# Flamingo-style block: cross-attention, mixture of experts, sixteen-head attention, gated feed-forward

A Trainium2 kernel in raw Bass, and a series of changes to it. Each change is traced through the code, then its result is given.

The kernel carries 1024 tokens through a first cross-attention, a mixture of experts in eight groups, sixteen-head attention over two 512-token halves, and a gated feed-forward. Each engine runs its own program inside one block, and counted semaphores are all that orders them across engines. Most matrix products are split by `three` into high and low parts: the scalar engine usually writes the high part, and the vector or pool engine the low part. Eight PSUM banks are reused by hand from phase to phase, so a bank passes from a matmul to the scalar read, then to the vector read, then to the next matmul through counts such as pmm, p_hi and p_lo. `all_heads` walks 32 head steps; `BACK` and `TURN` weave the residuals, layer norms and transposes of the neighbouring blocks into particular steps.

## The inputs

The reference program's inputs, by name, type and shape:

~~~text
x: float32 [4, 256, 256]
ctx_1024: float32 [4, 256, 128]
g_xattn: float32 [2]
g_ffn: float32 [2]
L0_xattn_Wq: float32 [128, 128]
L0_xattn_bq: float32 [128]
L0_xattn_Wk: float32 [128, 128]
L0_xattn_bk: float32 [128]
L0_ffn_gate_weight: float32 [32, 256]
L0_ffn_gate_up_proj: float32 [32, 192, 256]
L0_ffn_down_proj: float32 [32, 256, 96]
L1_xattn_Wq: float32 [256, 2048]
L1_xattn_Wk: float32 [128, 2048]
L1_xattn_Wv: float32 [128, 2048]
L1_xattn_Wo: float32 [2048, 256]
L1_xattn_gq: float32 [128]
L1_xattn_gk: float32 [128]
L1_ffn_gate_w: float32 [704, 256]
L1_ffn_up_w: float32 [704, 256]
L1_ffn_down_w: float32 [256, 704]
L1_ffn_gate_s: float32 [704]
L1_ffn_up_s: float32 [704]
L1_ffn_down_s: float32 [256]
~~~

## The kernel

This version passes the check below. Parts that the changes do not touch are left out, as marked.

~~~python
from contextlib import ExitStack
import concourse.bass as bass
from concourse import mybir
P = 128
BATCH, SEQ, DIM, CDIM = 4, 256, 256, 128
TOK = BATCH * SEQ
TILES = TOK // P
HALF = 512
HTILES = HALF // P
KT = DIM // P
OT_ = DIM // P
EXPERTS, TOPK, INTER = 32, 8, 96
THRESHOLD = 0.8
GROUP = 4
GROUPS = EXPERTS // GROUP
PARTS = INTER // 32
MW = 3 * DIM
HEADS, HD = 16, 128
FF = 704
FFT = FF // P
FFR = FF - FFT * P
EPS = 1e-5
# ... lines 23 to 26 left out
ALU = mybir.AluOpType
ACT = mybir.ActivationFunctionType
AX = mybir.AxisListType
BQ, BK, GQ, GK, DS, GS = 0, 1, 2, 3, 4, 6
US = GS + FFT
TAIL = US + FFT
NCOLS = TAIL + 1
class Signal:
    def __init__(self, sem):
        self.sem, self.n = sem, 0
    def on(self, ins, by=1):
        ins.then_inc(self.sem, by)
        self.n += by
        return self.n
def flamingo(nc, x_d, ctxn_d, ctxT_d, w0_d, cols_d, tailg_d, tailu_d, gates_d, gw_d, moe_d,
             wq_d, wk_d, wv_d, wo_d, wff_d, w2t_d, out_d, comb_d):
    ctx = ExitStack()
    with ctx:
# ... lines 45 to 58 left out
        def sem(name):
            return ctx.enter_context(nc.semaphore(name))
        bank = [ctx.enter_context(nc.psum_tensor(f"bank{i}", [P, 512], F32)) for i in range(8)]
# ... lines 62 to 64 left out
        OT = [place(f"OT{h}", [P, OT_, HALF], at=lnat + h * 4096) for h in range(2)]
# ... lines 66 to 95 left out
        R = top[0]
# ... lines 97 to 99 left out
        A = place("A", [P, TILES, SEQ], at=phat + 16384)
        AT = place("AT", [P, BATCH, 2, SEQ], at=phat + 24576)
# ... lines 102 to 125 left out
        CE = place("CE", [P, GROUPS, TOK], at=phat)
# ... lines 127 to 137 left out
        def put3(name, shape, dt=F32):
            t = place(name, shape, dt, at=a3[0])
            a3[0] = ends[name]
            return t
# ... lines 142 to 166 left out
        WFT = 2 * FFT + 1 + FFT
# ... lines 168 to 172 left out
        S = {}
        def signal(name):
            if name not in S:
                S[name] = Signal(sem(name))
            return S[name]
        NIT = GROUPS * PARTS
# ... lines 179 to 211 left out
        def f32(ap):
            return ap.bitcast(F32)
        def three(mm, out, wh_, wl_, mhi, mlo, start, stop):
            mm(out, wl_, mhi, start=start, stop=False, skip_group_check=True)
            mm(out, wh_, mhi, start=False, stop=False, skip_group_check=True)
            return mm(out, wh_, mlo, start=False, stop=stop, skip_group_check=True)
        def apart(engine, sem_, value):
            engine.wait_ge(sem_, value)
        def tile_cols(i, n=P):
            return slice(i * n, (i + 1) * n)
        LAST = 2 * HEADS - 1
        def all_heads(engine, step):
            for h in range(2):
                for N in ((0, 1), (HEADS, HEADS + 1))[h]:
                    step(N % HEADS, h, N % 2, N)
                with engine.Fori(1, HEADS // 2 - 2) as pair:
                    for par in range(2):
                        step(2 * pair + par, h, par, None)
                for N in range(h * HEADS + HEADS - 4, (h + 1) * HEADS):
                    step(N % HEADS, h, N % 2, N)
        def ahead(n, h, d):
            N = n + h * HEADS + d
            return (N % HEADS, N // HEADS, N) if isinstance(n, int) else (n + d, h, N)
        BACK = {HEADS - 4: (1, 0), HEADS - 3: (1, 1), 2 * HEADS - 4: (2, 0), 2 * HEADS - 3: (2, 1)}
        TURN = {HEADS - 2: (3, 0), HEADS - 1: (3, 1), 2 * HEADS - 2: (4, 0), 2 * HEADS - 1: (4, 1)}
        PIECE = 384
        HPB = (4, 5, 6, 7, 4, 5, 7, 7)
        block = ctx.enter_context(nc.Block())
        @block.sync
        def _(sp):
            sp.dma_start(ctxT[:], ctxT_d).then_inc(ld_ctxT, 16)
            sp.dma_start(w0[:], w0_d).then_inc(ld_ctxT, 16)
            sp.dma_start(cols[:, 0:TAIL], cols_d).then_inc(ld_small, 16)
            sp.dma_start(cols[0:FFR, TAIL:NCOLS], tailg_d).then_inc(ld_small, 16)
            sp.dma_start(cols[FFR:2 * FFR, TAIL:NCOLS], tailu_d).then_inc(ld_small, 16)
            sp.dma_start(gates[:], gates_d.partition_broadcast(P)).then_inc(ld_small, 16)
            for h in range(2):
                c = slice(h * HTILES, (h + 1) * HTILES)
                sp.dma_start(x[:, c, :], x_d.rearrange("(t p) d -> p t d", p=P)[:, c, :]).then_inc(ld_x[h], 16)
                c = tile_cols(h, HEADS * HD // 2)
# ... lines 252 to 254 left out
            def load_expert_tile(m, t, first):
                if not first:
                    apart(sp, ld_x[0], 16)
                    sp.wait_ge(w_lo, (m - 1) * PARTS + t + 1)
                sp.dma_start(wraw[t][:], moe_d[bass.ts(m * PARTS + t, P), :]).then_inc(w_ld[t], 16)
# ... lines 260 to 266 left out
            def load_combine(m):
                src = comb_d[bass.ds(m * GROUP, GROUP), :].unsqueeze(1).broadcast_to([GROUP, 32, TOK])
                sp.dma_start(CE[:, bass.ds(m, 1), :].rearrange("p a b -> p (a b)"), src).then_inc(ce_ld, 16)
# ... lines 270 to 276 left out
            def load_wq(n, N):
                if not (isinstance(N, int) and N == 0):
                    apart(sp, ld_x[0], 16)
                    sp.wait_ge(wq_s, N)
                sp.dma_start(wqraw[:], wq_d[:, bass.ts(n, KT * HD)]).then_inc(wq_ld, 16)
            def load_ph(n, N):
                if not (isinstance(N, int) and N == 0):
                    apart(sp, ld_x[0], 16)
                    sp.wait_ge(omm, N)
                for dst, src in ((phhi, PHhi), (phlo, PHlo)):
                    sp.dma_start(f32(dst[:]), f32(src[:].rearrange("p h o -> p (h o)")[:, bass.ts(n, DIM)])).then_inc(ph_ld, 16)
            def head_loads(n, h, par, at):
# ... lines 289 to 291 left out
                if at == 0:
                    sp.wait_ge(p_lo, 4)
                load_ph(n, n + h * HEADS)
                if at == 1:
                    sp.wait_ge(p_lo, 8)
                if h == 0 and at is None:
                    c = bass.ts(n - 2, PIECE)
# ... lines 299 to 312 left out
        def _(pool):
# ... lines 314 to 316 left out
            nc.gpsimd.memset(zeros[:].bitcast(F32), 0.0).then_inc(const, 1)
            pool.wait_ge(pch, 1)
            nc.gpsimd.affine_select(out=ident[:], in_=ident[:], compare_op=ALU.not_equal, fill=1.0, base=0,
                                    pattern=[[-1, P]], channel_multiplier=1).then_inc(const, 1)
            pool.wait_ge(csp_a, 1)
            nc.gpsimd.tensor_tensor(ctxTlo[:], ctxT[:], f32(ctxThi[:]), ALU.subtract).then_inc(csp_p, 1)
            def key_weights_low(ck):
                pool.wait_ge(csp_a, ck + 2)
                c = tile_cols(ck, 512)
                nc.gpsimd.tensor_tensor(wklo[:, c], wk[:, c], f32(wkhi[:, c]), ALU.subtract).then_inc(csp_p, 1)
            for ck in range(2):
                key_weights_low(ck)
            ch = [1]
            def rstd_of(group):
                k, tt = group
                pool.wait_ge(ln_var, k + 1)
                nc.gpsimd.tensor_scalar(veps[:, tt:tt + 2], mv[:, tt:tt + 2, 1], EPS, 1.0, ALU.add, ALU.mult).then_inc(pch, 1)
                ch[0] += 1
                pool.wait_ge(pch, ch[0])
                nc.gpsimd.tensor_tensor(rstd[:, tt:tt + 2], veps[:, tt:tt + 2], mhalf[:, 0:2], ALU.pow).then_inc(ln_rstd, 1)
            for b in range(BATCH):
# ... lines 338 to 342 left out
            def split_low(it, t):
                pool.wait_ge(w_hi, it + 1)
                nc.gpsimd.tensor_tensor(wlo[t][:], wraw[t][:], f32(whi[t][:]), ALU.subtract).then_inc(w_lo, 1)
            def key_scale(m, c):
                nc.gpsimd.tensor_tensor(rk[:, bass.ds(m, 1), c * 4:(c + 1) * 4].rearrange("p a b -> p (a b)"),
                                        kss[:, bass.ds(m, 1), c * 4:(c + 1) * 4].rearrange("p a b -> p (a b)"),
                                        mhalf[:, 0:4], ALU.pow).then_inc(rk_ok, 1)
            def key_squares(m, c, first=False):
                if not first:
                    pool.wait_ge(sq_sum, m * 4 + c)
                kv = kraw[:, bass.ds(m, 1), c * 512:(c + 1) * 512].rearrange("p a b -> p (a b)")
                nc.gpsimd.tensor_tensor(ksq[:], kv, kv, ALU.mult).then_inc(sq_ok, 1)
            def moe_pool(m, last=False):
                for t in range(PARTS):
                    it = m * PARTS + t
# ... lines 358 to 361 left out
                    if not (last and t > 0):
                        split_low(it + 2, (t + 2) % PARTS)
            pool.wait_ge(xt_tr, 4)
            for t in range(2):
                split_low(t, t)
            for c in range(4):
                pool.wait_ge(k_out, 8 * c + 1)
                key_squares(0, c, first=c == 0)
                if c:
# ... lines 371 to 373 left out
            moe_pool(GROUPS - 1, last=True)
            pool.wait_ge(sq_sum, 4 * TILES)
            key_scale(TILES - 1, 3)
            for b in range(2):
                rstd_of((8 + b, 2 * b))
            pool.wait_ge(csp, 1)
            nc.gpsimd.tensor_tensor(ctxlo[:], ctxn[:], f32(ctxhi[:]), ALU.subtract).then_inc(csp, 1)
            def norm_keys(n, H, N):
                nc.gpsimd.tensor_tensor(
                    kn[:], kraw[:, H * HTILES:(H + 1) * HTILES, bass.ts(n, HD)],
                    rk[:, H * HTILES:(H + 1) * HTILES, bass.ds(n, 1)].broadcast_to([P, HTILES, HD]),
                    ALU.mult).then_inc(kn_ok, 1)
            def query_scale(N, par):
                pool.wait_ge(q_ssout, N + 1)
                nc.gpsimd.tensor_tensor(qsc[par][:], qss[:], mhalf[:, 0:HTILES], ALU.pow).then_inc(q_sc, 1)
            def softmax_norm(N, par, b):
                pool.wait_ge(s_rec, 2 * N + b + 1)
                pm = Pm[par][:, b]
                nc.gpsimd.tensor_tensor(pm, pm, prec[par][:, b, :].unsqueeze(2).broadcast_to([P, 2, SEQ]),
                                        ALU.mult).then_inc(s_norm, 1)
            def query_weights_low(N):
                pool.wait_ge(wq_h, N + 1)
                nc.gpsimd.tensor_tensor(wqlo[:].rearrange("p a b -> p (a b)"), wqraw[:],
                                        f32(wqhi[:].rearrange("p a b -> p (a b)")), ALU.subtract).then_inc(wq_s, 1)
            def head_pool(n, h, par, at):
                N = n + h * HEADS
                if at is None or at + 2 <= LAST:
                    pool.wait_ge(kt_tr, N + 2)
                    norm_keys(*ahead(n, h, 2))
                softmax_norm(N, par, 0)
                if at != LAST:
                    query_scale(N + 1, 1 - par)
                softmax_norm(N, par, 1)
                if at is None or at + 2 <= LAST:
                    query_weights_low(N + 2)
                if h == 1 and at is None:
                    pool.wait_ge(ff_hi, n - 1)
                    flat = "p a b -> p (a b)"
                    c = bass.ts(n - 2, PIECE)
                    nc.gpsimd.tensor_tensor(wflo[:].rearrange(flat)[:, c], wff[:].rearrange(flat)[:, c],
                                            f32(wfhi[:].rearrange(flat)[:, c]), ALU.subtract).then_inc(ff_lo, 1)
                if at == 2 * HEADS - 4:
                    pool.wait_ge(ff_hi, 12)
                    nc.gpsimd.tensor_tensor(wflo2[:, 0, :], wff[:, WFT - 1, :], f32(wfhi[:, WFT - 1, :]),
                                            ALU.subtract).then_inc(ff_lo, 1)
                    pool.wait_ge(ff_lo, 11)
                    r = slice(FFR, 2 * FFR)
                    nc.gpsimd.tensor_tensor(wflo2[r, 1, :], wff[r, WFT, :], f32(wfhi[r, WFT, :]),
                                            ALU.subtract).then_inc(ff_lo, 1)
                    pool.wait_ge(ff_lo, 12)
                if at in BACK:
                    k, piece = BACK[at]
                    rstd_of((8 + 2 * k + piece, (k % 2) * HTILES + 2 * piece))
            pool.wait_ge(rk_ok, 4 * TILES)
            norm_keys(0, 0, 0)
            query_weights_low(0)
            query_weights_low(1)
            query_scale(0, 0)
            pool.wait_ge(kt_tr, 1)
            norm_keys(1, 0, 1)
            all_heads(pool, head_pool)
            for i in range(2):
                rstd_of((14 + i, HTILES + 2 * i))
        @block.scalar
        def _(s):
# ... lines 439 to 442 left out
            for h in range(2):
                s.wait_ge(proj, 2 * h + 1)
                act_(q0[:, tile_cols(h, HALF)], bank[h][:], ACT.Identity, bias=cols[:, BQ:BQ + 1]).then_inc(q0_out, 1)
            act_(tg[:], gates[:], ACT.Tanh).then_inc(tgr, 1)
            def key_weights_high(ck):
                s.wait_ge(ld_k[ck // 2], 16)
                c = tile_cols(ck, 512)
                act_(wkhi[:, c], wk[:, c], ACT.Copy).then_inc(csp_a, 1)
            def keys_out(ck, tts, first):
                for tt in tts:
                    s.wait_ge(kmm, ck * TILES + tt + 1)
                    act_(kraw[:, tt, bass.ts(ck, 512)], bank[first + tt % 4][:], ACT.Copy).then_inc(k_out, 1)
# ... lines 455 to 470 left out
            def xt_high(k, banks, half, kts=range(KT)):
                for kt in kts:
                    s.wait_ge(xt_tr, 2 * k + kt + 1)
                    act_(XThi[:, kt, tile_cols(half, HALF)], bank[banks[kt]][:], ACT.Copy).then_inc(xt_hi, 1)
# ... lines 475 to 482 left out
            def activate(n2, h, free):
                s.wait_ge(g_mm, n2 + 1)
                if free:
                    s.wait_ge(h_ok, n2 - 1)
                act_(act[h][:], bank[4 + 2 * h][:], ACT.Silu).then_inc(silu, 1)
            def hidden_high(n2, h, free):
                s.wait_ge(h_ok, n2 + 1)
                if free:
                    s.wait_ge(down, n2 - 1)
                act_(hidhi[h][:], hid[h][:], ACT.Copy).then_inc(h_hi, 1)
            def split_high(it, t, m, free):
                s.wait_ge(w_ld[t], 16 * (m + 1))
                if free:
                    s.wait_ge(down, it * 2 - 4)
                act_(whi[t][:], wraw[t][:], ACT.Copy).then_inc(w_hi, 1)
            def moe_act(m, first=False, last=False):
                for t in range(PARTS):
                    it = m * PARTS + t
# ... lines 501 to 516 left out
            with s.Fori(1, GROUPS - 1) as m:
                moe_act(m)
            moe_act(GROUPS - 1, last=True)
            def block_end(k, acc, scale):
                act_(OT[k % 2][:, 0, :], bank[acc][:], ACT.Copy, scale=scale).then_inc(ot_a, 1)
            for h in range(2):
                s.wait_ge(down, 2 * NIT - 1 + h)
                block_end(h, h, tg[:, 1:2])
            def head_product_high(j):
                s.wait_ge(pmm, j + 1)
                act_(PHhi[:, 2 * j:2 * j + 2, :].rearrange("p a b -> p (a b)"), bank[HPB[j]][:], ACT.Copy).then_inc(p_hi, 1)
            for j in range(4):
                head_product_high(j)
            act_(ctxhi[:], ctxn[:], ACT.Copy).then_inc(csp, 1)
            xt_high(2, (0, 2), 0)
            def keys_high(N):
                s.wait_ge(kt_tr, N + 1)
                act_(khi[:], bank[3][:], ACT.Copy, scale=gain[:, 0:1]).then_inc(k_hi, 1)
            def query_high(N):
                s.wait_ge(q_mm, N + 1)
                act_(qhi[:], bank[2][:], ACT.Copy).then_inc(q_hi, 1)
                act_(qsq[:], bank[2][:], ACT.Square).then_inc(q_sq, 1)
            def softmax_exp(N, par, b, first):
                s.wait_ge(s_bias, 2 * N + b + 1)
                if not first:
                    s.wait_ge(pt_tr, 2 * N - 3 + b)
                for i in range(2):
                    act_(Pm[par][:, b, i, :], bank[4 + b][:, tile_cols(i, SEQ)], ACT.Exp, bias=nbias[:, b, i:i + 1],
                         scale=qsc[par][:, 2 * b + i:2 * b + i + 1], accum_out=psumr[:, b, i:i + 1]).then_inc(s_exp, 1)
            def probs_high(N, b):
                s.wait_ge(pt_tr, 2 * N + b + 1)
                act_(PThi[:, b].rearrange("p a b -> p (a b)"), bank[6 + b][:], ACT.Copy).then_inc(pt_hi, 1)
            def out_high(N):
                s.wait_ge(av, N + 1)
                act_(ohi[:], bank[3][:], ACT.Copy).then_inc(o_hi, 1)
            def head_act(n, h, par, at):
                N = n + h * HEADS
# ... lines 554 to 564 left out
                    probs_high(N - 1, 0)
                    probs_high(N - 1, 1)
                if at == HEADS + 1:
                    s.wait_ge(omm, HEADS)
                    block_end(2, 0, tg[:, 2:3])
                if at != LAST:
                    query_high(N + 1)
                softmax_exp(N, par, 1, at in (0, 1))
            keys_high(0)
            head_product_high(4)
            head_product_high(5)
            query_high(0)
            head_product_high(6)
            all_heads(s, head_act)
            out_high(LAST - 1)
            for b in range(2):
                probs_high(LAST, b)
            out_high(LAST)
            s.wait_ge(omm, 2 * HEADS)
            block_end(3, 0, tg[:, 2:3])
            def ff_act(H, i):
                k = H * (FFT + 1) + i
                G, U = 4 + 2 * (i % 2), 5 + 2 * (i % 2)
                s.wait_ge(f_g, k + 1)
                if k >= 2:
                    s.wait_ge(f_h, k - 1)
                if i < FFT:
                    act_(act[i % 2][:], bank[G][:], ACT.Silu, scale=cols[:, GS + i:GS + i + 1]).then_inc(f_silu, 1)
                else:
                    act_(act[i % 2][FFR:2 * FFR, :], bank[G][0:FFR, :], ACT.Silu,
                         scale=cols[0:FFR, TAIL:NCOLS]).then_inc(f_silu, 1)
            def ff_high(H, i):
                k = H * (FFT + 1) + i
                s.wait_ge(f_h, k + 1)
                if k >= 2:
                    s.wait_ge(f_down, k - 1)
                r = slice(0, P) if i < FFT else slice(FFR, 2 * FFR)
                act_(hidhi[i % 2][r, :], hid[i % 2][r, :], ACT.Copy).then_inc(f_hi, 1)
            for k in range(2 * (FFT + 1)):
                ff_act(k // (FFT + 1), k % (FFT + 1))
                ff_high(k // (FFT + 1), k % (FFT + 1))
                if k == 3:
                    xt_high(5, (2, 3), 1)
                if k == FFT + 1:
                    s.wait_ge(f_down, FFT + 1)
                    block_end(4, 0, dscale[:, 0:1])
            s.wait_ge(f_down, 2 * (FFT + 1))
            block_end(5, 0, dscale[:, 0:1])
        @block.vector
        def _(v):
            V = nc.vector
            ch = [0]
            def step(ins):
                ins.then_inc(vch, 1)
                ch[0] += 1
            def settle():
                v.wait_ge(vch, ch[0])
            lnk = [0]
            def ln_stats(tt):
# ... lines 624 to 629 left out
                settle()
            def ln_apply(k, tt):
                v.wait_ge(ln_rstd, k + 1)
                for t in (tt, tt + 1):
                    V.tensor_scalar(xln[:, t, :], x[:, t, :], mv[:, t, 0:1], rstd[:, t:t + 1],
                                    ALU.subtract, ALU.mult).then_inc(ln_out, 1)
            def xt_low(k, banks, half, kts=range(KT)):
                for kt in kts:
                    v.wait_ge(xt_hi, 2 * k + kt + 1)
                    c = tile_cols(half, HALF)
                    V.tensor_tensor(XTlo[:, kt, c], bank[banks[kt]][:], f32(XThi[:, kt, c]), ALU.subtract).then_inc(xt_lo, 1)
            v.wait_ge(ld_small, 64)
            step(V.scalar_tensor_tensor(out=gain[:], in0=cols[:, GQ:GQ + 1], scalar=float(HD) ** 0.5,
# ... lines 643 to 649 left out
            for b in range(BATCH):
                v.wait_ge(energy, b + 1)
                V.tensor_reduce(nmax[:, 2 * b:2 * b + 2], bank[4 + b][:].rearrange("p (i m) -> p i m", i=2), AX.X, ALU.max,
                                negate=True).then_inc(a_max, 1)
                if b:
                    ln_stats(2 * b)
# ... lines 656 to 686 left out
            def bc(ap, shape):
                return ap.unsqueeze(2).broadcast_to(shape)
# ... lines 689 to 756 left out
            def hidden_low(n2, h):
                v.wait_ge(h_hi, n2 + 1)
                V.tensor_tensor(hidlo[h][:], hid[h][:], f32(hidhi[h][:]), ALU.subtract).then_inc(h_lo, 1)
            def key_sums(m, c):
                v.wait_ge(sq_ok, m * 4 + c + 1)
                V.tensor_reduce(kst[:], ksq[:].rearrange("p (h d) -> p h d", d=HD), AX.X, ALU.add).then_inc(sq_raw, 1)
                v.wait_ge(sq_raw, m * 4 + c + 1)
                V.tensor_scalar(kss[:, bass.ds(m, 1), c * 4:(c + 1) * 4].rearrange("p a b -> p (a b)"), kst[:],
                                HD * EPS, None, ALU.add).then_inc(sq_sum, 1)
            def moe_vec(m, last=False):
                v.wait_ge(ce_ld, 16 * (m + 1))
                for t in range(PARTS):
# ... lines 769 to 778 left out
            moe_vec(GROUPS - 1, last=True)
            def block_end(k, acc, scale):
                V.tensor_scalar(OT[k % 2][:, 1, :], bank[acc][:], scale, None, ALU.mult).then_inc(ot_v, 1)
            def residual(k, i, b):
                tt = (k % 2) * HTILES + 2 * i
                v.wait_ge(ot_tr, 2 * k + i + 1)
                xb = x[:, tt:tt + 2, :].rearrange("p a b -> p (a b)")
                V.tensor_tensor(xb, bank[b][:], xb, ALU.add).then_inc(x_new, 1)
                if k < 4:
                    v.wait_ge(x_new, 4 + 2 * k + i + 1)
                    ln_stats(tt)
            def ln_half(k):
                for i in range(2):
                    ln_apply(2 * k + 4 + i, (k % 2) * HTILES + 2 * i)
            for h in range(2):
                v.wait_ge(down, 2 * NIT - 1 + h)
                block_end(h, 2 + h, tg[:, 1:2])
            def head_product_low(j):
                v.wait_ge(p_hi, j + 1)
                ph = PHhi[:, 2 * j:2 * j + 2, :].rearrange("p a b -> p (a b)")
                pl = PHlo[:, 2 * j:2 * j + 2, :].rearrange("p a b -> p (a b)")
                V.tensor_tensor(pl, bank[HPB[j]][:], f32(ph), ALU.subtract).then_inc(p_lo, 1)
            def query_weights_high(N, ld):
                v.wait_ge(wq_ld, ld)
                if not (isinstance(N, int) and N == 0):
                    v.wait_ge(q_mm, N)
                w = wqhi[:].rearrange("p a b -> p (a b)")
                V.tensor_copy(w, wqraw[:]).then_inc(wq_h, 1)
            def keys_low(N):
                v.wait_ge(k_hi, N + 1)
                V.scalar_tensor_tensor(out=klo[:], in0=bank[3][:], scalar=gain[:, 0:1], in1=f32(khi[:]),
                                       op0=ALU.mult, op1=ALU.subtract).then_inc(k_lo, 1)
            def query_low(N):
                v.wait_ge(q_sq, N + 1)
                V.tensor_tensor(qlo[:], bank[2][:], f32(qhi[:]), ALU.subtract).then_inc(q_lo, 1)
            def query_squares(N):
                v.wait_ge(q_ss, N + 1)
                V.tensor_scalar(qss[:], bank[6][:, 0:HTILES], HD * EPS, None, ALU.add).then_inc(q_ssout, 1)
            def softmax_bias(N, par, b):
                v.wait_ge(s_mm, 2 * N + b + 1)
                V.tensor_reduce(smax[:, b, :], bank[4 + b][:].rearrange("p (i m) -> p i m", i=2), AX.X,
                                ALU.max).then_inc(s_max, 1)
                v.wait_ge(s_max, 2 * N + b + 1)
                v.wait_ge(q_sc, N + 1)
                V.scalar_tensor_tensor(out=nbias[:, b, :], in0=smax[:, b, :], scalar=-1.0, in1=qsc[par][:, 2 * b:2 * b + 2],
                                       op0=ALU.mult, op1=ALU.mult).then_inc(s_bias, 1)
            def softmax_recip(N, par, b):
                v.wait_ge(s_exp, 4 * N + 2 * b + 2)
                V.reciprocal(prec[par][:, b, :], psumr[:, b, :]).then_inc(s_rec, 1)
            def probs_low(N, b):
                v.wait_ge(pt_hi, 2 * N + b + 1)
                V.tensor_tensor(PTlo[:, b].rearrange("p a b -> p (a b)"), bank[6 + b][:],
                                f32(PThi[:, b].rearrange("p a b -> p (a b)")), ALU.subtract).then_inc(pt_lo, 1)
            def out_low(N):
                v.wait_ge(o_hi, N + 1)
                V.tensor_tensor(olo[:], bank[3][:], f32(ohi[:]), ALU.subtract).then_inc(o_lo, 1)
            flat = "p a b -> p (a b)"
            def head_vec(n, h, par, at):
                N = n + h * HEADS
                if at in (HEADS - 2, LAST - 1):
                    ln_half(TURN[at][0])
                if at is None or at >= 2:
                    out_low(N - 2)
                softmax_bias(N, par, 0)
                softmax_bias(N, par, 1)
                if at != LAST:
                    keys_low(N + 1)
                if at in BACK:
                    residual(*BACK[at], 2)
                if at in TURN:
                    k, kt = TURN[at]
                    xt_low(k, (2, 2), k % 2, [kt])
                if at == 0:
                    head_product_low(7)
                else:
                    probs_low(N - 1, 0)
                    probs_low(N - 1, 1)
                softmax_recip(N, par, 0)
                if at == HEADS + 1:
                    v.wait_ge(omm, HEADS)
                    block_end(2, 1, tg[:, 2:3])
                if at != LAST:
                    query_low(N + 1)
                    query_squares(N + 1)
                if at is None or at + 2 <= LAST:
                    query_weights_high(N + 2, 16 * (N + 3))
                if h == 1 and at is None:
                    v.wait_ge(ld_ff, 16 * 12)
                    c = bass.ts(n - 2, PIECE)
                    V.tensor_copy(wfhi[:].rearrange(flat)[:, c], wff[:].rearrange(flat)[:, c]).then_inc(ff_hi, 1)
                if at == 2 * HEADS - 4:
                    V.tensor_copy(wfhi[:, WFT - 1, :], wff[:, WFT - 1, :]).then_inc(ff_hi, 1)
                    V.tensor_copy(wfhi[FFR:2 * FFR, WFT, :], wff[FFR:2 * FFR, WFT, :]).then_inc(ff_hi, 1)
                softmax_recip(N, par, 1)
            query_weights_high(0, 16)
            residual(0, 0, 0)
            residual(0, 1, 2)
            head_product_low(0)
            ln_half(2)
            for j in range(1, 4):
                head_product_low(j)
            xt_low(2, (0, 2), 0)
            keys_low(0)
            head_product_low(4)
            head_product_low(5)
            query_low(0)
            query_weights_high(1, 32)
            head_product_low(6)
            query_squares(0)
            all_heads(v, head_vec)
            out_low(LAST - 1)
            for b in range(2):
                probs_low(LAST, b)
            out_low(LAST)
            v.wait_ge(omm, 2 * HEADS)
            block_end(3, 1, tg[:, 2:3])
            def ff_vec(H, i):
                k = H * (FFT + 1) + i
                G, U = 4 + 2 * (i % 2), 5 + 2 * (i % 2)
                if i < FFT:
                    v.wait_ge(f_u, H * FFT + i + 1)
                v.wait_ge(f_silu, k + 1)
                if k >= 2:
                    v.wait_ge(f_hi, k - 1)
                if i < FFT:
                    V.scalar_tensor_tensor(out=hid[i % 2][:], in0=bank[U][:], scalar=cols[:, US + i:US + i + 1],
                                           in1=act[i % 2][:], op0=ALU.mult, op1=ALU.mult).then_inc(f_h, 1)
                else:
                    r = slice(FFR, 2 * FFR)
                    V.scalar_tensor_tensor(out=hid[i % 2][r, :], in0=bank[G][r, :], scalar=cols[r, TAIL:NCOLS],
                                           in1=act[i % 2][r, :], op0=ALU.mult, op1=ALU.mult).then_inc(f_h, 1)
                v.wait_ge(f_hi, k + 1)
                r = slice(0, P) if i < FFT else slice(FFR, 2 * FFR)
                V.tensor_tensor(hidlo[i % 2][r, :], hid[i % 2][r, :], f32(hidhi[i % 2][r, :]), ALU.subtract).then_inc(f_lo, 1)
            for k in range(2 * (FFT + 1)):
                ff_vec(k // (FFT + 1), k % (FFT + 1))
                if k == 0:
                    residual(3, 0, 2)
                    residual(3, 1, 3)
                if k == 1:
                    ln_half(5)
                if k == 3:
                    xt_low(5, (2, 3), 1)
                if k == FFT + 1:
                    v.wait_ge(f_down, FFT + 1)
                    block_end(4, 1, dscale[:, 1:2])
                if k == FFT + 3:
                    residual(4, 0, 2)
                    residual(4, 1, 3)
            v.wait_ge(f_down, 2 * (FFT + 1))
# ... lines 929 to 932 left out
        def _(pe):
            mm, tr = nc.tensor.matmul, nc.tensor.transpose
            pe.wait_ge(ld_ctxT, 32)
            for j in (0, 2, 1, 3):
                mm(bank[j][:], w0[:, tile_cols(j // 2)], ctxT[:, tile_cols(j % 2, HALF)],
                   start=True, stop=True).then_inc(proj, 1)
            for b in range(BATCH):
                pe.wait_ge(q0_out, b // 2 + 1)
# ... lines 941 to 945 left out
            def key_tiles(ck, tts, first):
                for tt in tts:
# ... lines 948 to 950 left out
                    three(mm, bank[first + tt % 4][:], ctxThi[:, c], ctxTlo[:, c], wkhi[:, bass.ts(ck, 512)],
                          wklo[:, bass.ts(ck, 512)], True, True).then_inc(kmm, 1)
            pe.wait_ge(csp_p, 2)
            key_tiles(0, range(TILES), 0)
# ... lines 955 to 979 left out
            def xt_transpose(k, banks, half, kts=range(KT)):
                pe.wait_ge(ln_out, 8 + 4 * k + 4)
                for kt in kts:
                    for i in range(HTILES):
                        ins = tr(bank[banks[kt]][:, tile_cols(i)], xln[:, half * HTILES + i, tile_cols(kt)], ident[:])
                    ins.then_inc(xt_tr, 1)
# ... lines 986 to 993 left out
            for tt in range(TILES):
                pe.wait_ge(xt_lo, 2 if tt < HTILES else 4)
                for kt in range(KT):
                    ins = three(mm, bank[0][:, tile_cols(tt, EXPERTS)], XThi[:, kt, tile_cols(tt)], XTlo[:, kt, tile_cols(tt)],
# ... lines 998 to 1030 left out
            for j in range(4):
                mm(bank[j][:], zeros[:, 0:P], zeros[:], start=True, stop=False, skip_group_check=True)
            def moe_pe(m, last=False):
                for t in range(PARTS):
                    it = m * PARTS + t
# ... lines 1036 to 1043 left out
            def block_back(k, i, b):
                pe.wait_ge(ot_a, k + 1)
                pe.wait_ge(ot_v, k + 1)
                for j in range(2):
                    for o in range(OT_):
                        ins = tr(bank[b][:, j * DIM + o * P:j * DIM + (o + 1) * P],
                                 OT[k % 2][:, o, tile_cols(2 * i + j)], ident[:])
                ins.then_inc(ot_tr, 1)
            def head_product(j):
                for i in range(2):
                    ins = mm(bank[HPB[j]][:, tile_cols(i, DIM)], wv[:, 2 * j + i, :], wo[:, 2 * j + i, :],
                             start=True, stop=True)
                ins.then_inc(pmm, 1)
            block_back(0, 0, 0)
            block_back(0, 1, 2)
            pe.wait_ge(ld_v, 32)
            pe.wait_ge(weighted, 2 * NIT)
            for j in range(4):
                head_product(j)
            pe.wait_ge(x_new, 6)
            xt_transpose(2, (0, 2), 0)
            def keys_T(N):
                pe.wait_ge(kn_ok, N + 1)
                for i in range(HTILES):
                    ins = tr(bank[3][:, tile_cols(i)], kn[:, i, :], ident[:])
                ins.then_inc(kt_tr, 1)
            def queries(N, H):
                pe.wait_ge(wq_s, N + 1)
                c = tile_cols(H, HALF)
                for kt in range(KT):
                    ins = three(mm, bank[2][:], wqhi[:, kt, :], wqlo[:, kt, :], XThi[:, kt, c], XTlo[:, kt, c],
                                kt == 0, kt == KT - 1)
                ins.then_inc(q_mm, 1)
            def query_squares(N):
                pe.wait_ge(q_sq, N + 1)
                for i in range(HTILES):
                    ins = mm(bank[6][:, i:i + 1], qsq[:, tile_cols(i)], ones[:], start=True, stop=True)
                ins.then_inc(q_ss, 1)
            def scores(N):
                pe.wait_ge(k_lo, N + 1)
                pe.wait_ge(q_lo, N + 1)
                for b in range(2):
                    if not (isinstance(N, int) and N == 0):
                        pe.wait_ge(s_exp, 4 * N - 2 + 2 * b)
                    kc = tile_cols(b, SEQ)
                    for i in range(2):
# ... lines 1090 to 1093 left out
            def at_last(N):
                return isinstance(N, int) and N == LAST
            def probs_T(N, par):
                for b in range(2):
                    pe.wait_ge(s_norm, 2 * N + b + 1)
                    if b == 0:
                        pe.wait_ge(q_ssout, 2 * HEADS if at_last(N) else N + 2)
                    if not (isinstance(N, int) and N == 0):
                        pe.wait_ge(pt_lo, 2 * N - 1 + b)
                    for j in range(2):
                        for i in range(2):
                            ins = tr(bank[6 + b][:, j * SEQ + i * P:j * SEQ + (i + 1) * P], Pm[par][:, b, i, tile_cols(j)], ident[:])
                    ins.then_inc(pt_tr, 1)
            def weighted_context(N, H):
                pe.wait_ge(k_lo, 2 * HEADS if isinstance(N, int) and N + 2 > LAST else N + 3)
                for b in range(2):
                    pe.wait_ge(pt_lo, 2 * N + b + 1)
                    for j in range(2):
                        tt = H * HTILES + 2 * b + j
                        ins = three(mm, bank[3][:, tile_cols(b, SEQ)], ctxhi[:, tt, :], ctxlo[:, tt, :],
                                    PThi[:, b, j, :], PTlo[:, b, j, :], j == 0, j == 1)
                ins.then_inc(av, 1)
            def head_output(N, last):
                pe.wait_ge(o_lo, N + 1)
                pe.wait_ge(ph_ld, 32 * (N + 1))
                for o in range(OT_):
                    ins = three(mm, bank[o][:], phhi[:, tile_cols(o)], phlo[:, tile_cols(o)], ohi[:], olo[:], False, last)
                ins.then_inc(omm, 1)
            def open_output():
                for o in range(OT_):
                    mm(bank[o][:], zeros[:, 0:P], zeros[:], start=True, stop=False, skip_group_check=True)
            def head_pe(n, h, par, at):
                N = n + h * HEADS
# ... lines 1127 to 1130 left out
                    keys_T(N + 1)
                if at not in (0, 1):
                    head_output(N - 2, at == HEADS + 1)
                if at in BACK:
                    block_back(*BACK[at], 2)
                if at in TURN:
                    k, kt = TURN[at]
                    xt_transpose(k, (2, 2), k % 2, [kt])
                if at == 0:
                    head_product(7)
                else:
                    probs_T(N - 1, 1 - par)
                if at in BACK:
                    k, piece = BACK[at]
                    pe.wait_ge(x_new, 4 + 2 * k + piece + 1)
                if at in TURN:
                    k, kt = TURN[at]
                    pe.wait_ge(xt_lo, 2 * k + kt + 1)
                if at != LAST:
                    queries(N + 1, ahead(n, h, 1)[1])
                if at != 0:
                    weighted_context(N - 1, ahead(n, h, -1)[1])
                if at != LAST:
                    query_squares(N + 1)
                if at == HEADS + 1:
                    pe.wait_ge(ot_a, 3)
                    pe.wait_ge(ot_v, 3)
                    open_output()
            pe.wait_ge(ot_a, 2)
            pe.wait_ge(ot_v, 2)
            keys_T(0)
            for j in (4, 5):
                pe.wait_ge(p_lo, j - 3)
                head_product(j)
            pe.wait_ge(xt_lo, 6)
            queries(0, 0)
            open_output()
            pe.wait_ge(p_lo, 4)
            head_product(6)
            query_squares(0)
            pe.wait_ge(csp, 2)
            pe.wait_ge(p_lo, 7)
            all_heads(pe, head_pe)
            head_output(LAST - 1, False)
            probs_T(LAST, 1)
            weighted_context(LAST, 1)
            head_output(LAST, True)
            def ff_gate_up(H, i):
                k = H * (FFT + 1) + i
                G, U = 4 + 2 * (i % 2), 5 + 2 * (i % 2)
                if k >= 2:
                    pe.wait_ge(f_h, k - 1)
                c = tile_cols(H, HALF)
                for j in range(2 if i < FFT else 1):
                    for kt in range(KT):
                        ins = three(mm, bank[(G, U)[j]][:], wfhi[:, 2 * i + j, tile_cols(kt)], wflo[:, 2 * i + j, tile_cols(kt)],
                                    XThi[:, kt, c], XTlo[:, kt, c], kt == 0, kt == KT - 1)
                    ins.then_inc((f_g, f_u)[j], 1)
            def ff_down(H, i):
                k = H * (FFT + 1) + i
                pe.wait_ge(f_lo, k + 1)
                r = slice(0, P) if i < FFT else slice(FFR, 2 * FFR)
                t = 2 * FFT + 1 + i
                for o in range(OT_):
                    low = wflo[:, t, tile_cols(o)] if i < FFT - 1 else wflo2[r, i - FFT + 1, tile_cols(o)]
                    ins = three(mm, bank[o][:], wfhi[r, t, tile_cols(o)], low,
                                hidhi[i % 2][r, :], hidlo[i % 2][r, :], i == 0, i == FFT)
                ins.then_inc(f_down, 1)
            pe.wait_ge(ff_lo, 12)
            ff_gate_up(0, 0)
            ff_gate_up(0, 1)
            pe.wait_ge(xt_lo, 10)
            block_back(3, 0, 2)
            block_back(3, 1, 3)
            for k in range(2 * (FFT + 1)):
                if k == FFT + 1:
                    pe.wait_ge(ot_a, 5)
                    pe.wait_ge(ot_v, 5)
                ff_down(k // (FFT + 1), k % (FFT + 1))
                if k + 2 < 2 * (FFT + 1):
                    if k + 2 == FFT + 1:
                        pe.wait_ge(xt_lo, 12)
                    ff_gate_up((k + 2) // (FFT + 1), (k + 2) % (FFT + 1))
                if k == 2:
# ... lines 1215 to 1221 left out
def kernel(**inputs):
# ... lines 1223 to 1226 left out
    T = np.ascontiguousarray
# ... lines 1228 to 1262 left out
    args = [nc.dram_tensor(k, v.shape, F32, kind="ExternalInput").ap() for k, v in arrays.items()]
    args.append(nc.dram_tensor("result", (TOK, DIM), F32, kind="ExternalOutput").ap())
    args.append(nc.dram_tensor("combine", (EXPERTS, TOK), F32, kind="Internal").ap())
# ... lines 1266 to 1269 left out
~~~

## The check

Each version is built for the chip and then run in the instruction-level simulator with its race detector on. The run must end, and the outputs must be finite and agree with the reference within bounds. A version can fail by a data race (a PSUM bank conflict among them), a semaphore race, a deadlock, NaN or inf, wrong values, a read of memory that it has not written, or a refusal by the build. The simulator fills memory that was never written with NaN and refuses most reads of bytes that still belong to an earlier tile.

## Change 1, to the kernel above

This one passes the check and is taken as given; a later change starts from it.

~~~diff
--- before.py
+++ after.py
@@ -235,7 +235,7 @@
         BACK = {HEADS - 4: (1, 0), HEADS - 3: (1, 1), 2 * HEADS - 4: (2, 0), 2 * HEADS - 3: (2, 1)}
         TURN = {HEADS - 2: (3, 0), HEADS - 1: (3, 1), 2 * HEADS - 2: (4, 0), 2 * HEADS - 1: (4, 1)}
         PIECE = 384
-        HPB = (4, 5, 6, 7, 4, 5, 7, 7)
+        HPB = (3, 4, 5, 6, 7, 1, 7, 7)
         block = ctx.enter_context(nc.Block())
         @block.sync
         def _(sp):
@@ -401,6 +401,9 @@
                     pool.wait_ge(kt_tr, N + 2)
                     norm_keys(*ahead(n, h, 2))
                 softmax_norm(N, par, 0)
+                if at in BACK:
+                    k, piece = BACK[at]
+                    rstd_of((8 + 2 * k + piece, (k % 2) * HTILES + 2 * piece))
                 if at != LAST:
                     query_scale(N + 1, 1 - par)
                 softmax_norm(N, par, 1)
@@ -421,9 +424,6 @@
                     nc.gpsimd.tensor_tensor(wflo2[r, 1, :], wff[r, WFT, :], f32(wfhi[r, WFT, :]),
                                             ALU.subtract).then_inc(ff_lo, 1)
                     pool.wait_ge(ff_lo, 12)
-                if at in BACK:
-                    k, piece = BACK[at]
-                    rstd_of((8 + 2 * k + piece, (k % 2) * HTILES + 2 * piece))
             pool.wait_ge(rk_ok, 4 * TILES)
             norm_keys(0, 0, 0)
             query_weights_low(0)
@@ -525,7 +525,7 @@
             def head_product_high(j):
                 s.wait_ge(pmm, j + 1)
                 act_(PHhi[:, 2 * j:2 * j + 2, :].rearrange("p a b -> p (a b)"), bank[HPB[j]][:], ACT.Copy).then_inc(p_hi, 1)
-            for j in range(4):
+            for j in range(6):
                 head_product_high(j)
             act_(ctxhi[:], ctxn[:], ACT.Copy).then_inc(csp, 1)
             xt_high(2, (0, 2), 0)
@@ -571,8 +571,6 @@
                     query_high(N + 1)
                 softmax_exp(N, par, 1, at in (0, 1))
             keys_high(0)
-            head_product_high(4)
-            head_product_high(5)
             query_high(0)
             head_product_high(6)
             all_heads(s, head_act)
@@ -580,8 +578,6 @@
             for b in range(2):
                 probs_high(LAST, b)
             out_high(LAST)
-            s.wait_ge(omm, 2 * HEADS)
-            block_end(3, 0, tg[:, 2:3])
             def ff_act(H, i):
                 k = H * (FFT + 1) + i
                 G, U = 4 + 2 * (i % 2), 5 + 2 * (i % 2)
@@ -603,6 +599,9 @@
             for k in range(2 * (FFT + 1)):
                 ff_act(k // (FFT + 1), k % (FFT + 1))
                 ff_high(k // (FFT + 1), k % (FFT + 1))
+                if k == 0:
+                    s.wait_ge(omm, 2 * HEADS)
+                    block_end(3, 0, tg[:, 2:3])
                 if k == 3:
                     xt_high(5, (2, 3), 1)
                 if k == FFT + 1:
@@ -835,16 +834,20 @@
             flat = "p a b -> p (a b)"
             def head_vec(n, h, par, at):
                 N = n + h * HEADS
-                if at in (HEADS - 2, LAST - 1):
-                    ln_half(TURN[at][0])
                 if at is None or at >= 2:
                     out_low(N - 2)
                 softmax_bias(N, par, 0)
                 softmax_bias(N, par, 1)
+                if at in TURN and TURN[at][1] == 0:
+                    k = TURN[at][0] - 2
+                    ln_apply(9 + 2 * k, (k % 2) * HTILES + 2)
                 if at != LAST:
                     keys_low(N + 1)
                 if at in BACK:
-                    residual(*BACK[at], 2)
+                    k, piece = BACK[at]
+                    residual(k, piece, 2)
+                    if piece:
+                        ln_apply(8 + 2 * k, (k % 2) * HTILES)
                 if at in TURN:
                     k, kt = TURN[at]
                     xt_low(k, (2, 2), k % 2, [kt])
@@ -875,9 +878,10 @@
             residual(0, 1, 2)
             head_product_low(0)
             ln_half(2)
-            for j in range(1, 4):
+            for j in range(1, 3):
                 head_product_low(j)
             xt_low(2, (0, 2), 0)
+            head_product_low(3)
             keys_low(0)
             head_product_low(4)
             head_product_low(5)
@@ -890,8 +894,6 @@
             for b in range(2):
                 probs_low(LAST, b)
             out_low(LAST)
-            v.wait_ge(omm, 2 * HEADS)
-            block_end(3, 1, tg[:, 2:3])
             def ff_vec(H, i):
                 k = H * (FFT + 1) + i
                 G, U = 4 + 2 * (i % 2), 5 + 2 * (i % 2)
@@ -913,6 +915,8 @@
             for k in range(2 * (FFT + 1)):
                 ff_vec(k // (FFT + 1), k % (FFT + 1))
                 if k == 0:
+                    v.wait_ge(omm, 2 * HEADS)
+                    block_end(3, 1, tg[:, 2:3])
                     residual(3, 0, 2)
                     residual(3, 1, 3)
                 if k == 1:
@@ -1058,7 +1062,9 @@
             block_back(0, 1, 2)
             pe.wait_ge(ld_v, 32)
             pe.wait_ge(weighted, 2 * NIT)
-            for j in range(4):
+            pe.wait_ge(ot_a, 2)
+            pe.wait_ge(ot_v, 2)
+            for j in range(6):
                 head_product(j)
             pe.wait_ge(x_new, 6)
             xt_transpose(2, (0, 2), 0)
@@ -1156,25 +1162,16 @@
                     pe.wait_ge(ot_a, 3)
                     pe.wait_ge(ot_v, 3)
                     open_output()
-            pe.wait_ge(ot_a, 2)
-            pe.wait_ge(ot_v, 2)
+            pe.wait_ge(p_lo, 1)
             keys_T(0)
-            for j in (4, 5):
-                pe.wait_ge(p_lo, j - 3)
-                head_product(j)
             pe.wait_ge(xt_lo, 6)
             queries(0, 0)
+            pe.wait_ge(p_lo, 6)
             open_output()
-            pe.wait_ge(p_lo, 4)
             head_product(6)
             query_squares(0)
             pe.wait_ge(csp, 2)
-            pe.wait_ge(p_lo, 7)
             all_heads(pe, head_pe)
-            head_output(LAST - 1, False)
-            probs_T(LAST, 1)
-            weighted_context(LAST, 1)
-            head_output(LAST, True)
             def ff_gate_up(H, i):
                 k = H * (FFT + 1) + i
                 G, U = 4 + 2 * (i % 2), 5 + 2 * (i % 2)
@@ -1197,9 +1194,14 @@
                                 hidhi[i % 2][r, :], hidlo[i % 2][r, :], i == 0, i == FFT)
                 ins.then_inc(f_down, 1)
             pe.wait_ge(ff_lo, 12)
+            pe.wait_ge(xt_lo, 10)
+            pe.wait_ge(s_exp, 4 * (LAST + 1))
             ff_gate_up(0, 0)
+            head_output(LAST - 1, False)
+            probs_T(LAST, 1)
+            weighted_context(LAST, 1)
             ff_gate_up(0, 1)
-            pe.wait_ge(xt_lo, 10)
+            head_output(LAST, True)
             block_back(3, 0, 2)
             block_back(3, 1, 3)
             for k in range(2 * (FFT + 1)):
~~~

## Change 2, to the kernel above

~~~diff
--- before.py
+++ after.py
@@ -875,9 +875,10 @@
             residual(0, 1, 2)
             head_product_low(0)
             ln_half(2)
-            for j in range(1, 4):
+            for j in range(1, 3):
                 head_product_low(j)
             xt_low(2, (0, 2), 0)
+            head_product_low(3)
             keys_low(0)
             head_product_low(4)
             head_product_low(5)
@@ -890,8 +891,6 @@
             for b in range(2):
                 probs_low(LAST, b)
             out_low(LAST)
-            v.wait_ge(omm, 2 * HEADS)
-            block_end(3, 1, tg[:, 2:3])
             def ff_vec(H, i):
                 k = H * (FFT + 1) + i
                 G, U = 4 + 2 * (i % 2), 5 + 2 * (i % 2)
~~~

The change moves head_product_low(3) after xt_low(2, (0, 2), 0) on the vector engine and removes the block_end(3, 1, ...) call and its omm wait that preceded ff_vec. Two things are to be checked: whether p_lo still rises in the order that the waits before head_product(4) to head_product(6) assume, and whether ot_v reaches the count that block_back(3, 0, 2) awaits.

The vector engine still calls `head_product_low` in ascending order; only `xt_low(2, (0, 2), 0)` now stands between products 2 and 3. Products 4, 5 and 6 reuse banks 4, 5 and 7, and their waits for p_lo 1, 2 and 4 still mean that products 0, 1 and 3 have been read there. The `xt_low` ahead of product 3 needs the copies of `xt_high(2, (0, 2), 0)`, which rest on `xt_transpose(2, (0, 2), 0)`, and the tensor engine issues that transpose before all three. This place holds.

ot_v is raised only by the vector engine's `block_end`. Blocks 0 and 1 give 2, and `block_end(2, 1, tg[:, 2:3])` in head 17 gives 3. `block_back(3, 0, 2)` awaits ot_v 4. The next increment is `block_end(4, 1, ...)` at k = 6 of the vector's feed-forward loop.

At k = 0 of that loop the vector engine enters `residual(3, 0, 2)` and awaits ot_tr 7. That increment is on the last transpose of `block_back(3, 0, 2)`, which is waiting for ot_v 4 with 3 there. Neither engine can advance, and `ff_vec(0, 1)`, behind the residual, never raises f_h to 2 for the scalar engine.

Verdict: it deadlocks.

Result: the version deadlocked.

~~~text
DeadlockException: Deadlock detected!
simulate(): machine quiescent with 23 timeline(s) still parked — deadlock:
  core 0 I-1792: parked on SemWait { wait: SyncWait { sync_type: semaphore, id: 203, ant_name: Some("f_h"), wait_mode: sem_ge_imm, wait_value: Some(2), wait_reg: None }, receive_overhead_ns: 8 }
  core 0 I-1794: parked on DeviceAcquire { device: Engine { engine: Activation, component: WAIT_STAGE }, role: OTHER, parts: DeviceParts { mask: 65535, mode: 0 } }
  core 0 I-2973: parked on SemWait { wait: SyncWait { sync_type: semaphore, id: 133, ant_name: Some("ot_tr"), wait_mode: sem_ge_imm, wait_value: Some(7), wait_reg: None }, receive_overhead_ns: 7 }
  core 0 I-2975: parked on DeviceAcquire { device: Engine { engine: DVE, component: WAIT_STAGE }, role: OTHER, parts: DeviceParts { mask: 65535, mode: 0 } }
[cut]
~~~

## Change 3, to the kernel above

~~~diff
--- before.py
+++ after.py
@@ -397,13 +397,10 @@
                                         f32(wqhi[:].rearrange("p a b -> p (a b)")), ALU.subtract).then_inc(wq_s, 1)
             def head_pool(n, h, par, at):
                 N = n + h * HEADS
+                softmax_norm(N, par, 0)
                 if at is None or at + 2 <= LAST:
                     pool.wait_ge(kt_tr, N + 2)
                     norm_keys(*ahead(n, h, 2))
-                softmax_norm(N, par, 0)
-                if at != LAST:
-                    query_scale(N + 1, 1 - par)
-                softmax_norm(N, par, 1)
                 if at is None or at + 2 <= LAST:
                     query_weights_low(N + 2)
                 if h == 1 and at is None:
@@ -424,8 +421,9 @@
                 if at in BACK:
                     k, piece = BACK[at]
                     rstd_of((8 + 2 * k + piece, (k % 2) * HTILES + 2 * piece))
-            pool.wait_ge(rk_ok, 4 * TILES)
-            norm_keys(0, 0, 0)
+                if at != LAST:
+                    query_scale(N + 1, 1 - par)
+                softmax_norm(N, par, 1)
             query_weights_low(0)
             query_weights_low(1)
             query_scale(0, 0)
@@ -525,7 +523,7 @@
             def head_product_high(j):
                 s.wait_ge(pmm, j + 1)
                 act_(PHhi[:, 2 * j:2 * j + 2, :].rearrange("p a b -> p (a b)"), bank[HPB[j]][:], ACT.Copy).then_inc(p_hi, 1)
-            for j in range(4):
+            for j in range(6):
                 head_product_high(j)
             act_(ctxhi[:], ctxn[:], ACT.Copy).then_inc(csp, 1)
             xt_high(2, (0, 2), 0)
~~~

The change reorders head_pool, removes the initial rk_ok wait and norm_keys(0, 0, 0) on the pool engine, and extends the scalar engine's first head_product_high loop to six. Two things are to be checked: whether each p_hi count tells head_product_low that its own PHhi slice is written, and whether kn_ok reaches the count keys_T(0) awaits with head 0's keys in kn.

The scalar loop now calls `head_product_high(j)` for j from 0 to 5 ahead of `xt_high(2, (0, 2), 0)`, and the old calls for 4 and 5 remain after `keys_high(0)`. Those repeats would bring p_hi to 8 before product 6 is copied, so `head_product_low(6)`, awaiting 7, would be released by a second copy of slice 4. That fault lies behind `keys_high(0)`, which awaits kt_tr 1. Earlier stands j = 4, awaiting pmm 5, which comes from `head_product(4)`, issued after `keys_T(0)`.

`keys_T(0)` awaits kn_ok 1, and only `norm_keys` raises kn_ok. Without `norm_keys(0, 0, 0)` the pool's first call of `norm_keys` is `norm_keys(1, 0, 1)`, behind `pool.wait_ge(kt_tr, 1)`. The first kt_tr increment is on the last transpose of `keys_T(0)` itself.

Both counts stay 0. `head_product(4)` is never issued, pmm stays at 4, and the scalar engine stands in `head_product_high(4)`. xt_hi stays at 4, so the vector engine stops in `xt_low(2, (0, 2), 0)` awaiting 5.

Verdict: it deadlocks.

Result: the version deadlocked.

~~~text
DeadlockException: Deadlock detected!
simulate(): machine quiescent with 59 timeline(s) still parked — deadlock:
  core 0 I-1371: parked on SemWait { wait: SyncWait { sync_type: semaphore, id: 166, ant_name: Some("pmm"), wait_mode: sem_ge_imm, wait_value: Some(5), wait_reg: None }, receive_overhead_ns: 8 }
  core 0 I-1373: parked on DeviceAcquire { device: Engine { engine: Activation, component: WAIT_STAGE }, role: OTHER, parts: DeviceParts { mask: 65535, mode: 0 } }
  core 0 I-1374: parked on DeviceAcquire { device: Engine { engine: Activation, component: WAIT_STAGE }, role: OTHER, parts: DeviceParts { mask: 65535, mode: 0 } }
  core 0 I-1376: parked on DeviceAcquire { device: Engine { engine: Activation, component: WAIT_STAGE }, role: OTHER, parts: DeviceParts { mask: 65535, mode: 0 } }
[cut]
~~~

## Change 4, on top of change 1

~~~diff
--- before.py
+++ after.py
@@ -1143,13 +1143,14 @@
                     k, kt = TURN[at]
                     xt_transpose(k, (2, 2), k % 2, [kt])
                 if at == 0:
+                    pe.wait_ge(p_lo, 7)
                     head_product(7)
                 else:
                     probs_T(N - 1, 1 - par)
                 if at in BACK:
                     k, piece = BACK[at]
                     pe.wait_ge(x_new, 4 + 2 * k + piece + 1)
-                if at in TURN:
+                if at in TURN and at != LAST:
                     k, kt = TURN[at]
                     pe.wait_ge(xt_lo, 2 * k + kt + 1)
                 if at != LAST:
~~~

The change adds a p_lo wait directly before head_product(7) in head_pe and skips the xt_lo wait there when at equals LAST. Two things are to be checked: whether p_lo can reach 7 without anything that head_pe issues after that wait, and whether XTlo's first half and bank[2] are ordered after the last xt_low before ff_gate_up and block_back use them.

The seventh p_lo increment is on `head_product_low(6)`, which the vector engine issues before `all_heads`. It needs p_hi 7 from `head_product_high(6)`, which needs pmm 7 from `head_product(6)`, and the tensor engine issues that before `all_heads` too. The new wait also comes after `keys_T(N + 1)` of head 0, which awaits kn_ok 2. That count follows `query_scale(0, 0)`, hence q_ssout 1, raised by the vector's `query_squares(0)` behind `head_product_low(6)`. p_lo is therefore already 7 when the tensor engine arrives.

At step 31 `TURN` gives (4, 1), so the last `xt_low` there raises xt_lo to 10. After the skipped wait, `queries` and `query_squares` are barred by `if at != LAST:`, and `weighted_context` for head 30 writes bank[3] without touching XTlo. In the version it starts from, `pe.wait_ge(xt_lo, 10)` stands before `ff_gate_up(0, 0)`, which reads XTlo's first half, and `block_back(3, 0, 2)`, which writes bank[2], comes later still. Both uses remain ordered behind the vector's last read and write.

Verdict: it passes the check.

Result: the version passed the check.

## Change 5, to the kernel above

~~~diff
--- before.py
+++ after.py
@@ -1137,13 +1137,14 @@
                     k, kt = TURN[at]
                     xt_transpose(k, (2, 2), k % 2, [kt])
                 if at == 0:
+                    pe.wait_ge(p_lo, 7)
                     head_product(7)
                 else:
                     probs_T(N - 1, 1 - par)
                 if at in BACK:
                     k, piece = BACK[at]
                     pe.wait_ge(x_new, 4 + 2 * k + piece + 1)
-                if at in TURN:
+                if at in TURN and at != LAST:
                     k, kt = TURN[at]
                     pe.wait_ge(xt_lo, 2 * k + kt + 1)
                 if at != LAST:
~~~

The change adds a p_lo wait before head_product(7) in head_pe, repeating the one before all_heads, and skips the xt_lo wait there when at equals LAST. Two things are to be checked: whether ff_gate_up(0, 0) reads XTlo's first half only after the last xt_low has written it, and whether p_lo reaches 7 independently of what head_pe issues afterwards.

`ff_gate_up(0, 0)` stands before `pe.wait_ge(xt_lo, 10)`, and the wait skipped in head 31 was for that same count. The last `xt_low` into that half is called in vector head 31, ahead of `probs_low(N - 1, 0)` and `probs_low(N - 1, 1)`. After `all_heads` the vector engine goes on to `out_low(LAST)`, which raises o_lo to 32. The tensor engine awaits that count in `head_output(LAST, True)`, issued before `ff_gate_up(0, 0)`. The vector queue is a strict FIFO (the Trainium skill, "PSUM — Partial Sum Buffer"), so o_lo 32 follows the XTlo write. Step 31 issues no `queries`, and `block_back(3, 0, 2)` writes bank[2] behind the xt_lo wait that remains.

p_lo 7 comes from `head_product_low(6)`, which the vector engine issues before its own `all_heads`. Its source, `head_product(6)`, precedes `all_heads` on the tensor engine. `pe.wait_ge(p_lo, 7)` still stands directly before `all_heads(pe, head_pe)`, and a count that only rises is still at least 7 inside head 0. The repeated wait passes without depending on later work.

Verdict: it passes the check.

Result: the version passed the check.
